# A change to a kernel

A Trainium2 kernel in Tile. Each change is traced through the code before it is run; then its result is given, and at the end why.

## The reference

~~~python
import numpy as np
import jax
import jax.numpy as jnp
def _softmax(x, axis=-1):
    return jax.nn.softmax(x, axis=axis)
def _gelu(x):
    return jax.nn.gelu(x, approximate=True)
def _silu(x):
    return jax.nn.silu(x)
def _sigmoid(x):
    return jax.nn.sigmoid(x)
def _layernorm(x, axis=-1, eps=1e-05):
    m = jnp.mean(x, axis=axis, keepdims=True)
    v = jnp.var(x, axis=axis, keepdims=True)
    return (x - m) / jnp.sqrt(v + eps)
def _scatter_add(tgt, idx, src, axis=0):
    return tgt.at[idx].add(src)
def _segment_sum(src, seg, n):
    return jax.ops.segment_sum(src, seg, n)
kernel_name = 'mk_gnn_resnorm_d1_gnn_r8_8e77fd'
def setup_inputs(seed: int=0):
    np.random.seed(seed)
    _w = jnp.asarray
    def _rec_inputs():
        import jax
        import jax.numpy as jnp
        _gk = jax.random.key(seed)
        x = -0.000202 + 1 * jax.random.normal(jax.random.fold_in(_gk, 1), (12500, 128), jnp.float32)
        _s = jax.random.randint(jax.random.fold_in(_gk, 2), (200000,), 0, 12500, jnp.int32)
        _d = jax.random.randint(jax.random.fold_in(_gk, 3), (200000,), 0, 12500, jnp.int32)
        _loop = jnp.arange(12500, dtype=jnp.int32)
        src = jnp.concatenate([_s, _d, _loop])
        dst = jnp.concatenate([_d, _s, _loop])
        _o = jnp.argsort(dst, stable=True)
        src = src[_o]
        dst = dst[_o]
        edge_attr_64 = -5.3897e-05 + 0.999841 * jax.random.normal(jax.random.fold_in(_gk, 11), (412500, 64), jnp.float32)
        return (x, src, dst, edge_attr_64)
    x, src, dst, edge_attr_64 = _rec_inputs()
    def _L0_gnn_setup():
        import jax, jax.numpy as jnp
        import numpy as np
        N, E, D, DE, H = (6250, 50000, 128, 64, 8)
        EPS = 1e-05
        SLOPE = 0.2
        key = jax.random.key(seed)
        ks = jax.random.split(key, 16)
        def lin(k, fan_in, fan_out):
            return (jax.random.normal(k, (fan_in, fan_out), jnp.float32) / np.sqrt(fan_in)).astype(jnp.float32)
        return {'node_features': jax.random.normal(ks[0], (N, D), jnp.float32), 'edge_features': jax.random.normal(ks[1], (E, DE), jnp.float32), 'Wn': lin(ks[2], D, D), 'bn': jnp.zeros((D,), jnp.float32), 'Wq': lin(ks[3], D, D), 'bq': jnp.zeros((D,), jnp.float32), 'Wk': lin(ks[4], D, D), 'bk': jnp.zeros((D,), jnp.float32), 'Wv': lin(ks[5], D, D), 'bv': jnp.zeros((D,), jnp.float32), 'We': lin(ks[6], DE, D), 'be': jnp.zeros((D,), jnp.float32), 'A1': lin(ks[7], 3 * D, D), 'b1': jnp.zeros((D,), jnp.float32), 'A2': lin(ks[8], D, H), 'b2': jnp.zeros((H,), jnp.float32), 'gamma': jnp.ones((D,), jnp.float32), 'beta': jnp.zeros((D,), jnp.float32), 'edge_index': jax.random.randint(ks[9], (2, E), 0, N, dtype=jnp.int32)}
    _L0_gnn_all = _L0_gnn_setup()
    _L0_gnn_in = {k: v for k, v in _L0_gnn_all.items() if k in ('Wn', 'bn', 'Wq', 'bq', 'Wk', 'bk', 'Wv', 'bv', 'We', 'be', 'A1', 'b1', 'A2', 'b2', 'gamma', 'beta')}
    del _L0_gnn_all
    return {'x': x, 'src': src, 'dst': dst, 'edge_attr_64': edge_attr_64, 'L0_gnn_Wn': _L0_gnn_in['Wn'], 'L0_gnn_bn': _L0_gnn_in['bn'], 'L0_gnn_Wq': _L0_gnn_in['Wq'], 'L0_gnn_bq': _L0_gnn_in['bq'], 'L0_gnn_Wk': _L0_gnn_in['Wk'], 'L0_gnn_bk': _L0_gnn_in['bk'], 'L0_gnn_Wv': _L0_gnn_in['Wv'], 'L0_gnn_bv': _L0_gnn_in['bv'], 'L0_gnn_We': _L0_gnn_in['We'], 'L0_gnn_be': _L0_gnn_in['be'], 'L0_gnn_A1': _L0_gnn_in['A1'], 'L0_gnn_b1': _L0_gnn_in['b1'], 'L0_gnn_A2': _L0_gnn_in['A2'], 'L0_gnn_b2': _L0_gnn_in['b2'], 'L0_gnn_gamma': _L0_gnn_in['gamma'], 'L0_gnn_beta': _L0_gnn_in['beta']}
def reference(x, src, dst, edge_attr_64, L0_gnn_Wn, L0_gnn_bn, L0_gnn_Wq, L0_gnn_bq, L0_gnn_Wk, L0_gnn_bk, L0_gnn_Wv, L0_gnn_bv, L0_gnn_We, L0_gnn_be, L0_gnn_A1, L0_gnn_b1, L0_gnn_A2, L0_gnn_b2, L0_gnn_gamma, L0_gnn_beta):
    import jax
    import jax.numpy as jnp
    def _L0_gnn_ref(node_features, edge_features, Wn, bn, Wq, bq, Wk, bk, Wv, bv, We, be, A1, b1, A2, b2, gamma, beta, edge_index):
        import jax, jax.numpy as jnp
        import numpy as np
        N, E, D, DE, H = (6250, 50000, 128, 64, 8)
        EPS = 1e-05
        SLOPE = 0.2
        num_nodes = node_features.shape[0]
        h = node_features @ Wn + bn
        q = node_features @ Wq + bq
        k = node_features @ Wk + bk
        v = node_features @ Wv + bv
        eh = edge_features @ We + be
        src, tgt = (edge_index[0], edge_index[1])
        attn_in = jnp.concatenate([q[src], k[tgt], eh], axis=-1)
        hmid = jax.nn.leaky_relu(attn_in @ A1 + b1, SLOPE)
        scores = jax.nn.leaky_relu(hmid @ A2 + b2, SLOPE)
        w = jax.nn.softmax(scores.mean(axis=-1), axis=0)
        out = jax.ops.segment_sum(w[:, None] * v[tgt], src, num_segments=num_nodes)
        y = h + out
        mu = y.mean(axis=-1, keepdims=True)
        var = y.var(axis=-1, keepdims=True)
        return gamma * (y - mu) / jnp.sqrt(var + EPS) + beta
    edge_index = jnp.stack([src, dst])
    x = _layernorm(x + _L0_gnn_ref(x, edge_attr_64, L0_gnn_Wn, L0_gnn_bn, L0_gnn_Wq, L0_gnn_bq, L0_gnn_Wk, L0_gnn_bk, L0_gnn_Wv, L0_gnn_bv, L0_gnn_We, L0_gnn_be, L0_gnn_A1, L0_gnn_b1, L0_gnn_A2, L0_gnn_b2, L0_gnn_gamma, L0_gnn_beta, edge_index), axis=-1)
    return x
_drawn_inputs = setup_inputs
def setup_inputs(seed=0):
    import zlib
    import numpy as np
    out = dict(_drawn_inputs(seed))
    spreads = {'L0_gnn_bn': (0.0, 0.1),
     'L0_gnn_bq': (0.0, 0.8),
     'L0_gnn_bk': (0.0, 0.8),
     'L0_gnn_bv': (0.0, 2.0),
     'L0_gnn_be': (0.0, 0.8),
     'L0_gnn_b1': (0.0, 0.8),
     'L0_gnn_b2': (0.0, 0.8),
     'L0_gnn_gamma': (1.0, 0.2),
     'L0_gnn_beta': (0.0, 0.1)}
    factors = {'edge_attr_64': 55.476,
     'L0_gnn_Wq': 64.0,
     'L0_gnn_Wk': 58.138,
     'L0_gnn_Wv': 64.0,
     'L0_gnn_We': 56.515,
     'L0_gnn_A1': 55.839,
     'L0_gnn_A2': 53.817}
    for name, (base, spread) in spreads.items():
        noise = np.random.default_rng([zlib.crc32(name.encode()), seed]).standard_normal(out[name].shape)
        drawn = base * np.exp(spread * noise) if base else spread * noise
        out[name] = jnp.asarray(drawn.astype(out[name].dtype))
    for name, factor in factors.items():
        out[name] = (out[name] * factor).astype(out[name].dtype)
    return out
~~~

## The kernel

This version passes the check below. Parts that the changes do not touch are left out, as marked.

~~~python
from contextlib import ExitStack
import numpy as np
import concourse.bass as bass
import concourse.tile as tile
from concourse import bass_isa, mybir
from concourse._compat import with_exitstack
from concourse.masks import make_identity
FP = mybir.dt.float32
# ... lines 9 to 14 stand in the diff
PSUM = bass.MemoryType.PSUM
DRAM = bass.MemoryType.DRAM
P = 128
D = 128
DE = 64
H = 8
EPS = 1e-5
SLOPE = 0.2
NB = 7
GT = 8
CG = 4
BLKS = 6
MORE = 2
ROWS = 3
# ... lines 29 to 35 stand in the diff
LATE = 3
R = 4
WR = 260
CH = 104
class Plan:
    def __init__(self, n, e, nb, groups):
        self.n, self.e, self.nb, self.groups = n, e, nb, groups
        cut = [groups * c // 403 for c in CUTS] + [groups]
        self.parts = list(zip(cut[:-1], cut[1:]))
        def means(g0, g1):
            return [
                (min(e, g1 * GT * P) - g0 * GT * P) * max(0, -(-(n - b) // nb)) / n
                for b in range(nb)
            ]
        self.tiles = [
            max(-(-int(np.ceil(m + 4.4 * m**0.5)) // P) for m in means(*part))
            for part in self.parts
        ]
        most = max(self.tiles)
        self.cap = most * P
        self.trash = GT * P
        self.rows = nb * self.cap + self.trash
        self.fill = [
            [min(most, -(-int(most * P - m + 4.5 * m**0.5) // P)) for m in means(*part)]
            for part in self.parts[:TABS]
        ]
        self.lo = [[(most - f) * P for f in fill] for fill in self.fill]
        self.gate = max(
            g for g in range(self.parts[0][1])
            if all(m + 4.5 * m**0.5 <= lo for m, lo in zip(means(0, g), self.lo[0]))
        )
    def bounds(self):
        out = []
        first = np.arange(self.nb + 1) * self.cap
        for p in range(NP):
# ... lines 71 to 77 left out
):
    nc = tc.nc
    nb = x.shape[1]
    rows = P * nb
    T = src.shape[1]
    G = T // GT
    HALF = GT * P // 2
    const = ctx.enter_context(tc.tile_pool(name="gconst", bufs=1))
    dram = ctx.enter_context(tc.tile_pool(name="gdram", bufs=1, space=DRAM))
    tq = dram.tile([rows, D], FP, name="tq")
    tk = dram.tile([rows, D], FP, name="tk")
    tv = dram.tile([rows, D], FP, name="tv")
    acc = [dram.tile([rows + P, D], FP, name=f"acc{r}") for r in range(R)]
    srcI = const.tile([P, T], I32)
    nc.sync.dma_start(out=srcI, in_=src)
    nc.vector.tensor_scalar(srcI, srcI, rows - 1, None, op0=ALU.min)
    dstI = const.tile([P, T], I32)
# ... lines 95 to 108 left out
    def row_bcast(ap, n, name):
        t = const.tile([P, n], FP, name=name)
        nc.scalar.dma_start(out=t, in_=ap.to_broadcast([P, n]))
# ... lines 112 to 118 left out
    with tc.tile_pool(name="gprep", bufs=1) as prep, tc.tile_pool(
        name="gnodes", bufs=3
    ) as nodes, tc.tile_pool(name="gpprep", bufs=1, space=PSUM) as pprep, tc.tile_pool(
        name="gpnode", bufs=4, space=PSUM
    ) as pnode:
# ... lines 124 to 137 left out
        for g in range(nb // NB):
            xt = nodes.tile([D, NB, P], FP)
            nc.sync.dma_start(out=xt, in_=xT[:, g * NB : (g + 1) * NB, :])
            ns = nodes.tile([P, 4, NB, D], FP)
            for j in range(NB):
                pn = pnode.tile([P, 4 * D], FP)
                nc.tensor.matmul(pn, xt[:, j, :], Wf, start=True, stop=True)
                nc.vector.tensor_add(
                    ns[:, :, j, :],
# ... lines 147 to 149 left out
            for s, t in enumerate((tq, tk, tv, acc[0][:rows, :])):
                nc.sync.dma_start(
                    out=t.rearrange("(p b) d -> p b d", p=P)[:, g * NB : (g + 1) * NB, :],
                    in_=ns[:, s, :, :],
# ... lines 154 to 164 left out
    with tc.tile_pool(name="gea", bufs=3) as eap, tc.tile_pool(
        name="ggath", bufs=3
    ) as gp, tc.tile_pool(name="ghid", bufs=4) as hp, tc.tile_pool(
        name="gph", bufs=5, space=PSUM
    ) as php, tc.tile_pool(name="gpsc", bufs=2, space=PSUM) as pscp:
        for c0 in range(0, G, CG):
            ng = min(CG, G - c0)
            nt = ng * GT
# ... lines 173 to 212 left out
    t0 = n_edges // P
# ... lines 214 to 231 left out
    with tc.tile_pool(name="gvg", bufs=3) as vp, tc.tile_pool(
        name="gsel", bufs=2 * GT + 2
    ) as sp, tc.tile_pool(name="gscr", bufs=2) as scrp, tc.tile_pool(
        name="gidx", bufs=3
    ) as ip, tc.tile_pool(name="gso", bufs=3) as op_, tc.tile_pool(
        name="gpT", bufs=4, space=PSUM
    ) as pTp, tc.tile_pool(name="gpo", bufs=4, space=PSUM) as pop:
# ... lines 239 to 295 left out
    with tc.tile_pool(name="gfin", bufs=2) as fp, tc.tile_pool(name="gst", bufs=4) as stp:
# ... lines 297 to 312 left out
def first_layer(nc, prep, pprep, WqT, WkT, WeT, Wv, Wn, A1, bq, bk, be, bv, bn, b1):
# ... lines 314 to 322 left out
    for i, b in enumerate((bq, bk, be)):
# ... lines 324 to 329 left out
    nc.sync.dma_start(out=bias[:, 2, :], in_=bv.to_broadcast([P, D]))
    nc.sync.dma_start(out=bias[:, 3, :], in_=bn.to_broadcast([P, D]))
    b1_b = prep.tile([P, D], FP)
    nc.sync.dma_start(out=b1_b, in_=b1.to_broadcast([P, D]))
# ... lines 334 to 344 left out
    for s in range(3):
        nc.tensor.matmul(
            pb, cols[:, s : s + 1].to_broadcast([D, P]), A1s[:, s, :],
# ... lines 348 to 351 left out
def two_norms(nc, fp, stp, y, xs, gamma_b, beta_b, eps, out, norms=None):
# ... lines 353 to 363 left out
    def normed(to, y, mv, rstd):
        if norms is not None:
            off = stp.tile([P, NB], FP)
            nc.vector.scalar_tensor_tensor(
                off, mv[:, :, 0], -1.0, rstd, op0=ALU.mult, op1=ALU.mult
            )
            for j in range(NB):
                norms.activation(
                    to[:, j, :], y[:, j, :], AF.Identity, bias=off[:, j : j + 1],
# ... lines 373 to 375 left out
        for j in range(NB):
            nc.vector.tensor_scalar(
                to[:, j, :], y[:, j, :], mv[:, j, 0:1], rstd[:, j : j + 1],
                op0=ALU.subtract, op1=ALU.mult,
            )
    def wide(b):
        return b.rearrange("p (o d) -> p o d", o=1).to_broadcast([P, NB, D])
# ... lines 383 to 391 left out
    ctx, tc, plan, flag, x, xT, src, dst, dst_g, bounds, xN, ea, WqT, WkT, WeT, Wv, Wn, A1, A2,
    bq, bk, be, bv, bn, b1, b2, gamma, beta, out,
):
    nc = tc.nc
    nb = plan.nb
    T = src.shape[1]
    G = T // GT
    NBK = nb + 1
# ... lines 400 to 406 stand in the diff
    atab = [dram.tile([P, nb, D], FP, name=f"atab{p}") for p in range(NP)]
    rtab = [dram.tile([plan.rows, WR], FP, name=f"rtab{k}") for k in range(TABS)]
    dtab = dram.tile([G, EG], U8, name="dtab")
    stab = dram.tile([G, 1], I32, name="stab")
    ident = const.tile([P, P], FP)
    make_identity(nc, ident)
    identB = const.tile([P, P], BF)
    nc.vector.tensor_copy(identB, ident)
    iotaE = const.tile([P, P, 4], BF)
    nc.gpsimd.iota(iotaE, pattern=[[1, P], [0, 4]], base=0, channel_multiplier=0,
                   allow_small_or_imprecise_dtypes=True)
    iotaP = const.tile([P, 1], FP)
    nc.gpsimd.iota(iotaP, pattern=[[0, 1]], base=0, channel_multiplier=1,
# ... lines 420 to 425 left out
    nc.vector.tensor_reduce(A2s[:, H : H + 1], A2s[:, :H], AX.X, ALU.add)
    for j, part in enumerate((1.0, -1.0)):
        nc.vector.tensor_scalar(
            A2s[:, H + 1 + j : H + 2 + j], A2s[:, H : H + 1], part * SLOPE / (1 - SLOPE), None,
            op0=ALU.mult,
# ... lines 431 to 435 left out
    nc.vector.tensor_reduce(b2_r[:, H : H + 1], b2_r[:, :H], AX.X, ALU.add)
    for j, part in enumerate((1.0, -1.0)):
        nc.vector.tensor_scalar(
            b2_r[:, H + 1 + j : H + 2 + j], b2_r[:, H : H + 1], part * SLOPE / (1 - SLOPE), None,
            op0=ALU.mult,
        )
    nc.vector.memset(b2_r[:, H : H + 1], 0.0)
    b2_d = dram.tile([32, 1], FP, name="b2_d")
# ... lines 444 to 460 left out
    zeros = dram.tile([P, fmax, WR], FP, name="zeros")
# ... lines 462 to 467 left out
    def fill(k, n):
        b, top = 0, plan.tiles[k]
        while b < nb:
# ... lines 471 to 474 left out
            if a < top:
                yield b, m, a, top - a
            b += m
    def fill_top(k, n):
        top, most = plan.tiles[k], plan.cap // P
        if top < most:
            for b in range(0, nb, n):
                yield b, min(n, nb - b), top, most - top
    def fill_piece(k, b, m, a, f, source=None):
        cap = plan.cap
        piece = nc.sync.dma_start(
# ... lines 486 to 490 left out
            .to_broadcast([P, m, f * WR]),
# ... lines 492 to 496 left out
    TM = max(min(2, WIDTH // t) * t for t in plan.tiles)
# ... lines 498 to 504 left out
    ng = nb // NB
# ... lines 506 to 511 left out
    def kv_biased(ns, j, pn):
        nc.vector.tensor_add(
            ns[:, j, :, :], pn[:, : 2 * D].rearrange("p (s d) -> p s d", s=2), bias_kv
# ... lines 515 to 517 left out
    with tc.tile_pool(name="prep", bufs=1) as prep, tc.tile_pool(
        name="pprep", bufs=1, space=PSUM
    ) as pprep, tc.tile_pool(name="pnode", bufs=4, space=PSUM) as pnode:
# ... lines 521 to 527 left out
        ns = prep.tile([P, NB, 2, D], FP, name="ns")
        for j in range(NB):
            kv_biased(ns, j, kv_product(xt, pnode, j))
        skv = prep.tile([P, NB, 3, 2, D], BF, name="skv")
        rest = ns
        for s in range(3):
            nc.vector.tensor_copy(skv[:, :, s, :, :], rest)
            if s < 2:
                less = prep.tile([P, NB, 2, D], FP, name=f"less{s}")
                nc.vector.tensor_tensor(less, rest, skv[:, :, s, :, :], op=ALU.subtract)
                rest = less
        nc.sync.dma_start(out=kv_rows(0), in_=skv.rearrange("p b s t d -> p (b s t d)"))
# ... lines 540 to 545 stand in the diff
    srcl = const.tile([P, T], U8)
    twin = const.tile([P, T], U8)
    start = const.tile([1, G], I32)
    chunks = [(0, min(CH, G))] + [
        (g, min(g + CH // 2, G)) for g in range(CH, G, CH // 2)
    ]
    mm = const.tile([P, 2, len(chunks)], FP)
    nc.vector.memset(mm, 0.0)
    def edges(tmp, c, size):
        g0, g1 = chunks[c]
        m = g1 - g0
        dI = tmp.tile([size, EG], I32, name="dI")
        nc.sync.dma_start(out=dI[:m, :], in_=dst_g[g0:g1, :])
        ts = slice(g0 * GT, g1 * GT)
        sI = tmp.tile([P, size * GT], I32, name="sI")
        nc.sync.dma_start(out=sI[:, : m * GT], in_=src[:, ts])
        yield
        first = tmp.tile([size, 1], FP, name="first")
        nc.vector.tensor_scalar(
            first[:m, :], dI[:m, 0:1], float(nb * P - SPAN - 1), 0.0,
# ... lines 566 to 570 left out
        dl = tmp.tile([size, EG], BF, name="dl")
        nc.vector.tensor_scalar(dl[:m, :], dI[:m, :], first[:m, :], None, op0=ALU.subtract)
        row = tmp.tile([size, 1], I32, name="row")
        nc.vector.tensor_scalar(row[:m, :], first[:m, :], 3.0, None, op0=ALU.mult)
        nc.sync.dma_start(out=stab[g0:g1, :], in_=row[:m, :])
        yield
        nc.vector.tensor_reduce(mm[:m, 0, c : c + 1], dl[:m, :], AX.X, ALU.max)
        yield
        nc.vector.tensor_reduce(mm[:m, 1, c : c + 1], dl[:m, :], AX.X, ALU.min)
        nc.sync.dma_start(out=start[:, g0:g1], in_=stab[g0:g1, :].rearrange("g o -> o g"))
        yield
        q = tmp.tile([P, size * GT], FP, name="q")
        qm, sm = q[:, : m * GT], sI[:, : m * GT]
        nc.vector.tensor_scalar(
            qm, sm, 1.0 / nb, 0.5 / nb - 0.5, op0=ALU.mult, op1=ALU.add
        )
        nc.vector.tensor_scalar(qm, qm, 1.5 * 2.0**23, None, op0=ALU.add)
        nc.vector.tensor_scalar(qm, qm, 1.5 * 2.0**23, None, op0=ALU.subtract)
        yield
        nc.vector.tensor_copy(srcl[:, ts], qm)
        pad = tmp.tile([P, size * GT], FP, name="pad")
        nc.vector.tensor_scalar(
            pad[:, : m * GT], sm, nb * P - 0.5, float(nb), op0=ALU.is_gt, op1=ALU.mult
        )
        yield
        nc.vector.scalar_tensor_tensor(qm, qm, -float(nb), sm, op0=ALU.mult, op1=ALU.add)
# ... lines 597 to 599 left out
        tw = tmp.tile([P, size * GT], BF, name="tw")
        nc.vector.memset(tw, 0.0)
        tg = tw[:, : m * GT].rearrange("p (g t) -> p g t", t=GT)
        for d in range(1, GT):
            if d % 2:
                yield
            same = tmp.tile([P, size, GT], BF, name="same")
            nc.vector.tensor_tensor(
                same[:, :m, d:], bg[:, :, d:], bg[:, :, : GT - d], op=ALU.is_equal
# ... lines 609 to 611 left out
    with tc.tile_pool(name="tmp", bufs=1) as tmp:
        for _ in edges(tmp, 0, CH):
            pass
    def spans():
        lim = const.tile([P, 2], FP)
        for i, (op, most) in enumerate(((ALU.max, SPAN - 1.0), (ALU.min, 0.0))):
            nc.vector.tensor_reduce(lim[:, i : i + 1], mm[:, i, :], AX.X, op)
            sign = 1.0 if op == ALU.max else -1.0
            nc.vector.tensor_scalar(
                bad[:, i : i + 1], lim[:, i : i + 1], sign, -sign * most, op0=ALU.mult, op1=ALU.add
            )
    node = const.tile([P, 1], FP)
    nc.vector.tensor_scalar(node, iotaP, 1.0 / 3, -1.0 / 3, op0=ALU.mult, op1=ALU.add)
    nc.vector.tensor_scalar(node, node, 1.5 * 2.0**23, None, op0=ALU.add)
    nc.vector.tensor_scalar(node, node, 1.5 * 2.0**23, None, op0=ALU.subtract)
    spare = const.tile([P, 1], FP)
    nc.vector.tensor_scalar(
        spare, node, SPAN - 0.5, -512.0, op0=ALU.is_gt, op1=ALU.mult
    )
    nc.vector.tensor_add(node, node, spare)
    above = const.tile([P, P], BF)
# ... lines 633 to 637 left out
    rest = const.tile([P, P], BF)
    nc.vector.tensor_scalar(rest, above, -1.0, 1.0, op0=ALU.mult, op1=ALU.add)
    making = ctx.enter_context(ExitStack())
    def far(name, bufs, **k):
        return making.enter_context(tc.tile_pool(name=name, bufs=bufs, side="right", **k))
# ... lines 643 to 652 left out
    qp = pool("qs", 3)
    slp = pool("sl", 7)
    rowp = pool("row", 2)
    op_ = pool("oht", 3)
# ... lines 657 to 681 left out
    def make(p):
# ... lines 683 to 712 left out
        def onehots(g):
            if g >= G:
                return
            oh = lp.tile([P, 2, NBK, 4], BF)
# ... lines 717 to 731 left out
            for r in (slice(0, 3),) if g + 1 < G or first else (slice(0, 2), slice(2, 3)):
                to = wide[:, r, : 3 * P]
                cols = slice(3 * P * r.start, min(3 * P * r.stop, ids.shape[1]))
                if r.start:
                    to = to[:, :, : cols.stop - cols.start]
# ... lines 737 to 857 left out
        for g in range(g0, g1):
            yield
# ... lines 860 to 865 left out
            yield
            evacuate(g, 0, pk)
            yield
            before(g + 1)
            yield
            pk = rows(g, 2)
            masked(g + 1)
            yield
# ... lines 874 to 878 left out
            yield
        if p == NP - 1:
            ended()
    units = []
    for p, t in enumerate(plan.tiles):
        wide = max(1, min(2, WIDTH // t))
        units += [
            (p, list(range(b, min(b + wide, nb))), t) for b in range(0, nb, wide)
        ]
    NU = len(units)
# ... lines 889 to 896 left out
    def spare_buffer(i):
        j = i - (NU - sum(p == NP - 1 for p, _, _ in units))
        return int(j >= 0 and j % (BLKS + MORE) % (BLKS // MORE + 1) == BLKS // MORE)
    def lags(p, nk):
        L, e = 2 * nk, 1
        turn = 11 if nk > 3 else 12
        if p == NP - 1:
            return last_lags(nk)
        f = L + 4 + 3 * e
        return dict(
# ... lines 907 to 910 left out
            select=f + 1 + e, weigh=f + 3 + e, add=f + 5 + e, total=f + 4 + e + L,
            store=f + 7 + e + L,
        )
    def last_lags(nk):
        L, e = 2 * nk, int(nk > 3)
        turn, f = 12 + e, L + 6 + e
        return dict(
# ... lines 918 to 920 left out
            old=f - 1, lowered=f + 6 + e, select=f + 1 + e, weigh=f + 3 + e, add=f + 5 + e,
            total=f + 4 + e + L, store=f + 7 + e + L,
        )
    def sums_of(bp):
        plans, s0, first, free, done, starts, ends = [], 19, None, ([], []), [], {}, {}
        for p, bs, t in units:
            nt = len(bs) * t
            nk = -(-nt // 4)
            o = lags(p, nk)
            if plans:
                s0 += plans[-1][4]["every"]
            mine = free[spare_buffer(len(plans))]
# ... lines 933 to 935 left out
            s0 = max(s0, load_at + lead - 1)
            if first is not None:
                s0 = max(s0, first - o["maxima"])
            if len(done) > 1:
                s0 = max(s0, done[-2] + 1 - o["heads"])
            load_at = max(load_at, s0 - lead)
            mine.append(s0 + o["total"] - 1)
            done.append(s0 + o["total"])
            first = s0 + o["maxima"] + 2 * nk
            starts.setdefault(p, load_at)
            ends[p] = load_at
            plans.append((nt, nk, s0, load_at, o))
# ... lines 948 to 950 left out
        def load(i):
            p, bs, t = units[i]
            cap, n, m = plan.cap, plans[i][0], len(bs)
            rt = (late["blk"] if spare_buffer(i) else bp).tile([P, TM, WR], FP, name="rt")
            nc.sync.dma_start(
                out=rt[:, :n, :].rearrange("p (u t) w -> p u (t w)", u=m),
                in_=rtab[p % TABS][bs[0] * cap : (bs[0] + m) * cap, :]
                .rearrange("(u c) w -> u c w", u=m)[:, : t * P, :]
                .rearrange("u (p t) w -> p u (t w)", p=P),
            )
# ... lines 961 to 967 stand in the diff
            )
            state[i]["qs"] = qs
        def sources(i):
            st, nt = state[i], plans[i][0]
            st["sl"] = slp.tile([P, TM], BF, name="sl")
            p, bs, t = units[i]
            nc.vector.scalar_tensor_tensor(
                st["sl"][:, :nt], masks[p][:, bs[0] * t : (bs[-1] + 1) * t], -1e30,
                st["rt"][:, :nt, 2 * D], op0=ALU.mult, op1=ALU.add,
            )
        def turn(i):
            st, nt = state[i], plans[i][0]
            st["pT"] = late.get("turn", pscp).tile([P, 4 * P], FP, name="psc")
            nc.tensor.matmul(
                st["pT"][:nt, :P], st["sl"][:, :nt], identB, start=True, stop=True
            )
        def turned(i):
            st, nt = state[i], plans[i][0]
            st["slT"] = scp.tile([TM, P], U8, name="slT")
            nc.vector.tensor_scalar(
                st["slT"][:nt, :], st.pop("pT")[:nt, :P], 0.0, None, op0=ALU.max
            )
        def put(i):
            st, nt = state[i], plans[i][0]
            st["row"] = srow.tile([TM, P], U8, name="row")
            nc.sync.dma_start(out=st["row"][:nt, :], in_=st.pop("slT")[:nt, :])
        def spread(i):
            st, nt = state[i], plans[i][0]
            st["rowB"] = late.get("row", rowp).tile([P, TM * P], U8, name="rowB")
            nc.sync.dma_start(
                out=st["rowB"][:, : nt * P],
                in_=st.pop("row")[:nt, :].rearrange("t e -> (t e)")[None, :]
                .to_broadcast([P, nt * P]),
            )
# ... lines 1002 to 1011 stand in the diff
            turns[0] += 1
            ph = (late["ph"] if late and turns[0] % 4 > 1 else php).tile(
                [D, 4 * P], FP, name="ph"
            )
            for j in range(n):
                nc.tensor.matmul(
                    ph[:, j * P : (j + 1) * P], st["rt"][:, t0 + j, :D], ident,
                    is_transpose=True, start=(j == 0), stop=False,
                )
            t, j0 = units[i][2], t0
# ... lines 1022 to 1031 stand in the diff
                st["hm"][t0 - c] = hp.tile([D, TM * P], FP, name="hm")
            st["ph", k] = ph
        def sloped(i, t0, c, n, k):
            hm = state[i]["hm"][t0 - c][:, c * P : (c + n) * P]
            nc.scalar.activation(hm, state[i]["ph", k][:, : n * P], AF.Copy, scale=SLOPE)
        def leaky(i, t0, c, n, k):
            hm, ph = state[i]["hm"][t0 - c][:, c * P : (c + n) * P], state[i].pop(("ph", k))
            nc.vector.tensor_tensor(hm, ph[:, : n * P], hm, op=ALU.max)
        def slices(m):
            sw = -(-m // 4)
            return sw, [(j, min(sw, m - j)) for j in range(0, m, sw)]
        def scores(i, t0, m):
# ... lines 1044 to 1047 left out
            for q, (j, n) in enumerate(sl):
# ... lines 1049 to 1052 left out
            full = sum(n == sw for _, n in sl)
            st["z"] = psc, [(0, 32 * full, sw)] + [
                (32 * q, 32 * q + 32, n) for q, (_, n) in enumerate(sl) if q >= full
            ]
        def above_zero(i):
            st = state[i]
            psc, pieces = st["z"]
            st["z"] = z = zp_.tile([P, 4 * P], FP, name="z")
            for p0, p1, n in pieces:
# ... lines 1062 to 1064 left out
        def heads(i, t0, m):
# ... lines 1066 to 1070 left out
            for j in range(sw):
                nv = sum(n > j for _, n in sl)
# ... lines 1073 to 1077 left out
        def maxima(i):
            st, nt = state[i], plans[i][0]
            st["S"] = scp.tile([P, TM], FP, name="S")
            nc.vector.scalar_tensor_tensor(
                st["S"][:, :nt], st["sl"][:, :nt], 0.0, st["psS"][:, :nt],
                op0=ALU.min, op1=ALU.add,
            )
            st["mx"] = scp.tile([P, 1], FP, name="mx")
            nc.vector.tensor_reduce(st["mx"], st["S"][:, :nt], AX.X, ALU.max)
        def maximum(i):
            st = state[i]
            psS = st["psS"]
            nc.tensor.matmul(
                psS[:, :P], st.pop("mx").to_broadcast([P, P]), ident, start=True, stop=True
            )
        def reference(i):
# ... lines 1094 to 1096 left out
            nc.vector.tensor_reduce(m1, psS[:, :P], AX.X, ALU.max)
            nc.vector.scalar_tensor_tensor(
                ref[:, u : u + 1], m1, -1.0 / H, ref[:, last[0] : last[0] + 1],
                op0=ALU.mult, op1=ALU.min,
            )
            last[0] = u
        def weights(i):
            st, nt, u = state[i], plans[i][0], i
            st["w"] = scp.tile([P, TM], FP, name="w")
            nc.scalar.activation(
                st["w"][:, :nt], st.pop("S")[:, :nt], AF.Exp, bias=ref[:, u : u + 1],
                scale=1.0 / H, accum_out=sums[:, u : u + 1],
            )
        def select(i, t0, n):
            st = state[i]
            ohs = selp.tile([P, P, 4], BF, name="ohs")
            nc.vector.tensor_tensor(
                ohs[:, :, :n], iotaE[:, :, :n],
                st["sl"][:, t0 : t0 + n].rearrange("p (o t) -> p o t", o=1)
                .to_broadcast([P, P, n]),
                op=ALU.is_equal,
# ... lines 1118 to 1128 left out
        def before_it(i):
            p, bs, _ = units[i]
            if p:
                old = oldp.tile([P, 2, D], FP, name="old")
                nc.sync.dma_start(out=old[:, : len(bs), :], in_=atab[p - 1][:, bs[0] : bs[-1] + 1, :])
                state[i]["old"] = old
        def lowered(i):
            p, bs, _ = units[i]
            here, m = refs[:, bs[0] : bs[-1] + 1], len(bs)
# ... lines 1138 to 1142 left out
            nc.scalar.activation(here, ref[:, i : i + 1].to_broadcast([P, m]), AF.Copy)
        def add(i, t0, n):
            st, t = state[i], units[i][2]
# ... lines 1146 to 1152 left out
        def total(i):
            st, (p, bs, _) = state[i], units[i]
            m, psS = len(bs), st.pop("psS")
# ... lines 1156 to 1161 left out
            old, by = st.pop("old"), st.pop("by")
            for u in range(m):
                nc.vector.scalar_tensor_tensor(
                    st["part"][:, u, :], old[:, u, :], by[:, u : u + 1],
                    psS[:, (1 + u) * P : (2 + u) * P], op0=ALU.mult, op1=ALU.add,
                )
        def store(i):
            p, bs, _ = units[i]
# ... lines 1170 to 1175 stand in the diff
            do(s0 + o["turn"], turn, i)
            do(s0 + o["turned"], turned, i)
# ... lines 1178 to 1186 stand in the diff
                do(s + o["leaky"], leaky, i, c, c, n, k, late=1)
            do(s0 + o["scores"], scores, i, 0, nt)
            do(s0 + o["above"], above_zero, i)
            do(s0 + o["heads"], heads, i, 0, nt)
            do(s0 + o["maxima"], maxima, i)
            do(s0 + o["maximum"], maximum, i, late=1)
            do(s0 + o["reference"], reference, i)
            do(s0 + o["weights"], weights, i)
            do(s0 + o["old"], before_it, i)
            do(s0 + o["lowered"], lowered, i)
            for j, t0 in enumerate(range(0, nt, 4)):
                n = min(4, nt - t0)
                do(s0 + o["select"] + 2 * j, select, i, t0, n)
                do(s0 + o["weigh"] + 2 * j, weigh, i, t0, n)
                do(s0 + o["add"] + 2 * j, add, i, t0, n)
            do(s0 + o["total"], total, i)
            do(s0 + o["store"], store, i)
        tail = plans[NU - sum(p == NP - 1 for p, _, _ in units)][3]
        closing(bp, do, tail, s0 + o["weights"], s0 + o["store"])
        order = lambda at: [(fn, args) for _, fn, args in sorted(at, key=lambda x: x[0])]
        return [order(steps.get(s, [])) for s in range(max(steps) + 1)], [
            max(starts[p] - HOLD, ends[p - 1] + 1) if p else 0 for p in range(NP)
        ]
    def closing(bp, do, s0, s1, s2):
        gb = {}
        def wide(b):
            return b.rearrange("p (o d) -> p o d", o=1).to_broadcast([P, NB, D])
        def three(b, k):
            return b[:, k * NB * D : (k + 1) * NB * D].rearrange("p (b d) -> p b d", d=D)
        def rows_x(g):
# ... lines 1217 to 1219 left out
            nc.sync.dma_start(out=t[:, NB * D : NB * D + D], in_=beta.to_broadcast([P, D]))
# ... lines 1221 to 1226 left out
        def load_gamma():
            gb["gamma"] = late["gamma"].tile([P, D], FP, name="gamma")
            nc.sync.dma_start(out=gb["gamma"], in_=gamma.to_broadcast([P, D]))
        for g in range(ng):
            do(s0 + 24 + 12 * g, rows_x, g)
            do(s0 + 30 + 12 * g, moved, g)
            do(s0 + 34 + 12 * g, put_x, g)
        do(s0 + 30, load_gamma)
# ... lines 1235 to 1242 left out
        def whole():
            gb["zp"] = scp.tile([P, 1], FP, name="zp")
            nc.vector.tensor_mul(gb["zz"], sums, gb["fac"])
            nc.vector.tensor_reduce(gb["zp"], gb["zz"], AX.X, ALU.add)
# ... lines 1247 to 1254 left out
        def scaled_all():
            nc.vector.tensor_scalar(gb["facs"], gb["facs"], gb["rs"], None, op0=ALU.mult)
        def checked(k):
            if k == 0:
                gb["bd"] = scp.tile([P, 1], FP, name="bd")
                nc.vector.tensor_reduce(gb["bd"], bad, AX.X, ALU.max)
# ... lines 1261 to 1264 left out
            else:
                b1x = scp.tile([1, 1], FP, name="b1x")
                nc.vector.tensor_reduce(b1x, gb["pm"][0:1, P : 2 * P], AX.X, ALU.max)
# ... lines 1268 to 1277 left out
        def fetch(st):
            bl = st["bl"]
            rt = bp.tile([P, TM, WR], FP, name="rt").rearrange("p t w -> p (t w)")
            for k, (name, of) in enumerate((("hs", htab), ("part", atab[NP - 1]), ("xs", xtab))):
# ... lines 1282 to 1295 left out
        def diagonals(st):
            t = late["end"].tile([P, 2, 2, WR], FP, name="rec").rearrange("p a b w -> p (a b w)")
            st["dg"] = three(t, 0)
            nc.gpsimd.tensor_mul(
                st["dg"], wide(ident),
                gb["facs"][:, st["bl"]].rearrange("p (b o) -> p b o", o=1)
                .to_broadcast([P, NB, D]),
# ... lines 1303 to 1322 left out
        def stats(st, k):
# ... lines 1324 to 1328 left out
            for n, name in enumerate(("sum", "dif", "rstd", "off")):
# ... lines 1330 to 1332 left out
        def spread(st, k):
# ... lines 1334 to 1336 left out
            nc.vector.scalar_tensor_tensor(dif, dif, 0.25, dif, op0=ALU.mult, op1=ALU.mult)
            nc.vector.tensor_add(st["sum", k], s6[:, :, 1], s6[:, :, 4])
            nc.vector.scalar_tensor_tensor(
                rstd, rstd, 1.0 / D, dif, op0=ALU.mult, op1=ALU.add
# ... lines 1341 to 1343 left out
        def scales(st, k):
            nc.vector.reciprocal(st["rstd", k], st["rstd", k])
            nc.vector.scalar_tensor_tensor(
                st["off", k], st["sum", k], -0.5, st["rstd", k], op0=ALU.mult, op1=ALU.mult
            )
        def normed(st, to, k):
            for j in range(NB):
                nc.scalar.activation(
                    st[to][:, j, :], st["y", k][j], AF.Identity, bias=st["off", k][:, j : j + 1],
# ... lines 1353 to 1356 left out
        groups = [dict(bl=slice(g * NB, (g + 1) * NB)) for g in range(ng)]
        def at(s, t, fn, *args):
            if 0 <= t < ng:
                do(s, fn, groups[t], *args)
        first = s1 + 8
        for t in range(-2, ng + 3):
            s = first + t
            at(s, t + 2, fetch)
            at(s, t + 1, diagonals)
            at(s, t - 1, gained)
            at(s, t + 1, joined)
            at(s, t - 1, added)
            at(s, t, stats, 1)
            at(s, t - 3, scales, 2)
            at(s, t - 3, normed, "o", 2)
            at(s, t, spread, 1)
            at(s, t, root, 1)
            at(s, t - 2, stats, 2)
            at(s, t, scales, 1)
            at(s, t - 2, spread, 2)
            at(s, t, normed, "n1", 1)
            at(s, t - 2, root, 2)
            at(s, t - 3, leave)
    tab_pool = ctx.enter_context(ExitStack())
    xp, np_, tmp = (
        tab_pool.enter_context(tc.tile_pool(name=name, bufs=bufs))
# ... lines 1383 to 1393 stand in the diff
                rest = less
                yield
    def tables():
        jobs = [(True, c) for c in range(1, ng)] + [(False, g) for g in range(ng)]
        xts = {}
        def load_x(i):
            if i < len(jobs):
                kv, g = jobs[i]
# ... lines 1402 to 1406 left out
        yield
        for i, (kv, g) in enumerate(jobs):
            load_x(i + 1)
            xt = xts.pop(i)
            ns = np_.tile([P, NB, 2, D], FP, name=f"ns{i % 2}")
            w, bias = (Wkv, bias_kv) if kv else (Wqh, bias_qh)
            for j in range(NB + 1):
# ... lines 1414 to 1420 left out
                if j:
                    nc.vector.tensor_tensor(
                        ns[:, j - 1, :, :].rearrange("p s d -> p (s d)"), before[:, : 2 * D],
                        bias.rearrange("p s d -> p (s d)"), op=ALU.add,
                    )
                yield
            sp = np_.tile([P, NB, 3, 2, D], BF, name="sp")
            if kv:
                yield from parts3([sp[:, :, s, :, :] for s in range(3)], ns, 2)
                nc.sync.dma_start(
                    out=kv_rows(g), in_=sp.rearrange("p b s t d -> p (b s t d)")
# ... lines 1432 to 1441 stand in the diff
                    out=qtab[:, bl, :], in_=sq.rearrange("p b s o d -> p b (s o d)")
                )
            yield
    def later():
        for c in range(1, len(chunks)):
            yield from edges(tmp, c, CH // 2)
            yield
    def covered():
        most = np_.tile([1, G], FP, name="most")
        g = 0
        while g < G:
            h = g
            while h < G and ready.get(h, ng) == ready.get(g, ng):
                h += 1
            nc.vector.memset(most[:, g:h], float(3 * NB * P * ready.get(g, ng) - P))
            g = h
        nc.vector.tensor_tensor(most, start, most, op=ALU.subtract)
        nc.vector.tensor_reduce(bad[0:1, 2 + 2 * NP : 3 + 2 * NP], most, AX.X, ALU.max)
    with tc.manual_schedule():
        done = 0
        for p in range(NP + 1):
            a = make(p) if p < NP else iter(())
            na = 6 * (plan.parts[p][1] - plan.parts[p][0]) if p < NP else 0
            if p == 1:
                steps, starts = sums_of(pool("blk", BLKS))
            if p == NP:
# ... lines 1468 to 1475 left out
            until = 0 if p == 0 else starts[p] if p < NP else len(steps)
            n0 = na * 9 // 10
            fills = []
            if p == 0:
                i0 = 0
                for k, i1 in enumerate((6 * plan.gate - 12, n0)):
                    pieces = list(fill(k, 2))
                    fills += [
                        (i0 + (i1 - i0) * j // len(pieces), (k, *piece))
                        for j, piece in enumerate(pieces)
                    ]
                    i0 = i1
            if 0 < p <= TABS:
                pieces = list(fill_top(p - 1, 2))
                fills = [
                    (na // 8 + na * j // (2 * len(pieces)), (p - 1, *piece, zeros))
                    for j, piece in enumerate(pieces)
                ]
            fills = fills[::-1]
            tabs, made, nt = tables() if p == 0 else iter(()), 0, 1 + (2 * ng - 1) * (NB + 7)
            more, sent, ne = later() if p == 0 else iter(()), 0, 11 * (len(chunks) - 1)
            for i, _ in enumerate(a):
                while fills and fills[-1][0] <= i:
                    fill_piece(*fills.pop()[1])
                while made < nt and made * n0 < i * nt:
# ... lines 1501 to 1513 left out
            for _ in tabs:
                pass
            for _ in more:
# ... lines 1517 to 1521 left out
def kernel_body(tc, n, n_edges, x, xT, src, dst, dst_g, bounds, xN, *rest):
    nc = tc.nc
    plan = Plan(n, n_edges, x.shape[1], src.shape[1] // GT)
    with tc.tile_pool(name="flag", bufs=1) as fpool:
        flag = fpool.tile([1, 1], I32)
# ... lines 1527 to 1532 left out
def kernel(**inputs):
    import concourse.bacc as bacc
    from concourse.bass_utils import run_bass_kernel_spmd as run
# ... lines 1536 to 1538 left out
    nb = -(-n // (P * NB)) * NB
# ... lines 1540 to 1584 left out
~~~

## The check

Each version is built for the chip and then run in the instruction-level simulator with its race detector on. The run must end, and the outputs must be finite and agree with the reference within bounds. A version can fail by a data race, a semaphore race, a deadlock, NaN or inf, wrong values, a read of memory that it has not written, or a refusal by the build. The simulator fills memory that was never written with NaN and refuses most reads of bytes that still belong to an earlier tile. Tile gives a tile its slot at its first write; tiles of one tag take their slots in the order in which the code first writes them, while other ready work may be reordered; a deadlock over slots is found when the kernel is built.

## Change 1, to the kernel above

~~~diff
--- before.py
+++ after.py
@@ -9,6 +9,7 @@
 BF = mybir.dt.bfloat16
 I32 = mybir.dt.int32
 U8 = mybir.dt.uint8
+HF = mybir.dt.float16
 AF = mybir.ActivationFunctionType
 ALU = mybir.AluOpType
 AX = mybir.AxisListType
@@ -29,7 +30,7 @@
 XA = 3
 SPAN = 42
 NP = 6
-CUTS = 0, 73, 146, 219, 281, 343
+CUTS = 0, 62, 135, 208, 281, 343
 TABS = 2
 WIDTH = 14
 HOLD = 7
@@ -400,7 +401,7 @@
     EG = GT * P
     const = ctx.enter_context(tc.tile_pool(name="const", bufs=1))
     dram = ctx.enter_context(tc.tile_pool(name="dram", bufs=1, space=DRAM))
-    qtab = dram.tile([P, nb, 3 * D], BF, name="qtab")
+    qtab = dram.tile([P, nb, 2 * D], HF, name="qtab")
     kvtab = dram.tile([nb * P, 6 * D], BF, name="kvtab")
     htab = dram.tile([P, nb, D], FP, name="htab")
     xtab = dram.tile([P, nb, D], FP, name="xtab")
@@ -540,6 +541,7 @@
         nc.vector.tensor_copy(WeS, We_)
         for to, of in ((Wqh, W), (bias_qh, bias)):
             nc.vector.tensor_copy(to, of[:, 0:4:3, :])
+    power = const.tile([P, nb], FP)
     bad = const.tile([P, 4 + 2 * NP], FP)
     nc.vector.memset(bad, -1.0)
     blk = const.tile([P, T], BF)
@@ -961,7 +963,7 @@
             state[i] = dict(rt=rt, hm={}, oh={}, sel={})
         def load_q(i):
             bs = units[i][1]
-            qs = qp.tile([P, 2, 3, D], BF, name="qs")
+            qs = qp.tile([P, 2, 2, D], HF, name="qs")
             nc.sync.dma_start(
                 out=qs[:, : len(bs), :, :].rearrange("p b s d -> p b (s d)"),
                 in_=qtab[:, bs[0] : bs[-1] + 1, :],
@@ -1002,10 +1004,13 @@
         def onehot(i, t0, n, k):
             st = state[i]
             st["oh"][k] = op_.tile([P, 4 * P], BF, name="ohT")
-            nc.vector.tensor_scalar(
-                st["oh"][k][:, : n * P], st["rowB"][:, t0 * P : (t0 + n) * P], iotaP, None,
-                op0=ALU.is_equal,
-            )
+            _, bs, t = units[i]
+            for u in range(t0 // t, (t0 + n - 1) // t + 1):
+                a, b = max(t0, u * t), min(t0 + n, (u + 1) * t)
+                nc.vector.tensor_scalar(
+                    st["oh"][k][:, (a - t0) * P : (b - t0) * P], st["rowB"][:, a * P : b * P],
+                    iotaP, power[:, bs[u] : bs[u] + 1], op0=ALU.is_equal, op1=ALU.mult,
+                )
         def hidden(i, t0, c, n, k):
             st = state[i]
             oh = st["oh"].pop(k)
@@ -1022,10 +1027,10 @@
             while j0 < t0 + n:
                 j1 = min(t0 + n, (j0 // t + 1) * t)
                 cols = slice((j0 - t0) * P, (j1 - t0) * P)
-                for s in range(3):
+                for s in range(2):
                     nc.tensor.matmul(
                         ph[:, cols], st["qs"][:, j0 // t, s, :], oh[:, cols], start=False,
-                        stop=(s == 2 and j1 == t0 + n),
+                        stop=(s == 1 and j1 == t0 + n),
                     )
                 j0 = j1
             if c == 0:
@@ -1170,6 +1175,12 @@
             nc.sync.dma_start(
                 out=atab[p][:, bs[0] : bs[-1] + 1, :], in_=state.pop(i)["part"][:, : len(bs), :]
             )
+        def pieces(i):
+            _, bs, t = units[i]
+            per_block = [u * t + c for u in range(len(bs)) for c in range(0, t, 4)]
+            nt, nk = plans[i][:2]
+            at = (per_block if len(per_block) == nk else list(range(0, nt, 4))) + [nt]
+            return list(zip(at[:-1], at[1:]))
         for i, (nt, nk, s0, load_at, o) in enumerate(plans):
             do(load_at, load, i)
             do(s0 + o["sources"], sources, i)
@@ -1178,9 +1189,8 @@
             do(s0 + o["turned"], put, i)
             do(s0 + o["spread"], spread, i)
             do(s0 + o["q"], load_q, i)
-            for k in range(nk):
-                c = 4 * k
-                n, s = min(4, nt - c), s0 + 2 * k
+            for k, (c, c1) in enumerate(pieces(i)):
+                n, s = c1 - c, s0 + 2 * k
                 do(s + o["onehot"], onehot, i, c, n, k)
                 do(s, hidden, i, c, c, n, k)
                 do(s + o["sloped"], sloped, i, c, c, n, k, late=1)
@@ -1383,11 +1393,34 @@
         for name, bufs in (("xq", 2), ("nq", 1), ("eq", 1))
     )
     empties(np_)
+    def powers(g, q):
+        most = power[:, g * NB : (g + 1) * NB]
+        less = np_.tile([P, NB], FP, name="least")
+        nc.vector.tensor_reduce(most, q, AX.X, ALU.max)
+        nc.vector.tensor_reduce(less, q, AX.X, ALU.min)
+        yield
+        nc.vector.scalar_tensor_tensor(
+            most, less, -1.0, most, op0=ALU.mult, op1=ALU.max
+        )
+        nc.vector.tensor_scalar(most, most, 2.0**-70, None, op0=ALU.max)
+        bits = most.bitcast(I32)
+        nc.vector.tensor_scalar(bits, bits, 0x7F800000, None, op0=ALU.bitwise_and)
+        inv = np_.tile([P, NB], FP, name="inverse")
+        nc.vector.tensor_scalar(
+            inv.bitcast(I32), bits, -1.0, float((254 + 14) << 23), op0=ALU.mult, op1=ALU.add
+        )
+        nc.vector.tensor_scalar(most, most, 2.0**-14, None, op0=ALU.mult)
+        yield
+        nc.vector.tensor_tensor(
+            q, q, inv.rearrange("p (b o) -> p b o", o=1).to_broadcast([P, NB, D]), op=ALU.mult
+        )
+        yield
     def parts3(to, rest, half):
-        for s in range(3):
+        most = len(to) - 1
+        for s in range(most + 1):
             nc.scalar.activation(to[s], rest, AF.Copy)
             yield
-            if s < 2:
+            if s < most:
                 less = np_.tile([P, NB, 2, D], FP, name=f"less{s}")
                 less = less[:, :, :half, :]
                 nc.vector.tensor_tensor(less, rest, to[s], op=ALU.subtract)
@@ -1432,10 +1465,9 @@
                 )
                 made_rows[0] = g + 1
             else:
-                sq = sp.rearrange("p b s t d -> p (b s t d)")[:, : NB * 3 * D].rearrange(
-                    "p (b s o d) -> p b s o d", b=NB, s=3, o=1
-                )
-                yield from parts3([sq[:, :, s, :, :] for s in range(3)], ns[:, :, 0:1, :], 1)
+                sq = np_.tile([P, NB, 2, 1, D], HF, name="sq")
+                yield from powers(g, ns[:, :, 0, :])
+                yield from parts3([sq[:, :, s, :, :] for s in range(2)], ns[:, :, 0:1, :], 1)
                 bl = slice(g * NB, (g + 1) * NB)
                 nc.sync.dma_start(out=htab[:, bl, :], in_=ns[:, :, 1, :])
                 nc.sync.dma_start(
~~~

### Trace

1. The diff, in order.
 - `HF` names float16.
 - `CUTS` becomes 0, 62, 135, 208, 281, 343. It moves `Plan.parts`, `tiles`, `fill`, `lo` and the `rtab` fills.
 - `qtab` becomes `[P, nb, 2*D]` fp16.
 - `power`, a const tile `[P, nb]` fp32, is new.
 - `qs` becomes `[P, 2, 2, D]` fp16.
 - `onehot` multiplies by `power` per block.
 - `hidden` runs two q matmuls instead of three.
 - `pieces(i)` replaces the cuts at `4*k`.
 - `powers` is new, with tags `least` and `inverse`; `parts3` takes its length from `to`.
 - The q job writes a new tile `sq` in `np_`.

2. Plan numbers. n = 12500, nb = 98, and 403 groups of 1024 edges. Parts hold 62, 73, 73, 73, 62 and 60 groups. For 62: m = 63488·128/12500 = 650.1, plus 4.4·25.5 gives 762, so 6 tiles. For 73: 765.5 + 121.7 = 887, so 7 tiles. The last part: 627 + 110 = 738, so 6. `tiles` = [6,7,7,7,6,6], `cap` = 896, same as before. Random counts stay about 4.6 deviations under capacity.

3. Do the fills of table 0 cover every slot that part 0 reads? `fill[0]` = ceil(360/128) = 3, so `lo` = 512, and the low estimate of a block is 650 − 115 = 535, above 512. `fill(0, 2)` has `top` = 6 and covers tiles 4 and 5; part 0 reads `[: t * P]`, 768 rows. Nothing unwritten is read. `gate`: at g = 40, 419.4 + 92.2 = 511.6, under 512, so gate = 40. The fills go out for i below 6·40 − 12 = 228, before group 40 begins near 240.

4. Part 2 reuses `rtab[0]` with 7 tiles. Who writes tile 6 of each block? `fill_top(0, 2)` now yields 49 pieces `(b, 2, 6, 1)`, where it formerly yielded none. They run at p = 1, from i = 54 to about 273, with `zeros` as source. Part 0's loads run in p = 1 too but stop at row 768 of each block, so the bytes are disjoint. Part 2 scatters only at p = 2. For k = 1, `top` = 7 = `most` and the list is empty; the division by `len(pieces)` is never evaluated. The dependency lines inside `fill_piece` are left out. The tile-6 writes are disjoint from part 0's printed load range.

5. Table production. A q job now yields (NB+1) + 3 from `powers` + 3 from `parts3` + 1 = NB+8, while `nt` counts NB+7. Does a q row go missing? The kv jobs come first and keep NB+7, so `made_rows` and `ready` keep their rate; n0 is 372·9//10 = 334, so they advance faster per group. The surplus of ng = 14 steps is drained by `for _ in tabs: pass`. `qtab` is read only by `load_q`, whose steps are built at p = 1. Closed.

6. Chunk 0 covers groups 0 to 103, part 0 needs 62, and `later` is drained the same way by `for _ in more`. Nothing is missing.

7. `powers` by numbers. `most` = max(−min, max) = |q|max, floored at 2^-70, so the biased exponent E ≥ 57. The AND with 0x7F800000 is raw-bit; the Trainium skill's page on DVE scalar operands says such an immediate is a raw pattern and AND is exact. Then `bits`·(−1) + (268<<23): both values are a small integer times 2^23, hence exact in fp32 even beyond 2^24. The result (268−E)<<23 is at most 211<<23, under 2^31, so int32 holds it. Its float value is 2^(14−e). Scaled q lies in magnitude below 2^15, under fp16's maximum. `power` = 2^e·2^-14 is the exact inverse. No inf, no zero divide.

8. Precision. The first fp16 part leaves at most 8 of 2^14; the second leaves about 2^-9 to 2^-8. That is near 2^-22 of the row maximum, close to three bf16 parts. `power` is a power of two and exact in bf16's exponent range.

9. Is the scaling attached to the right index? `ns` has node on partition and block on the free axis; `power[:, g*NB:(g+1)*NB]` keeps this. In `hidden` the contraction runs over partition, with `qs[p, d]` against `oh[p, e]`, and `oh` = (rowB == p)·`power[p, bs[u]]`. The inverse lands on the same row and block. Masked slots become node 0 through `max` with 0, whose power is finite.

10. Operand legality. `iotaP` and `power` are both fp32 `[P,1]`, as the two pointer scalars must share a dtype. The matmul takes fp16 stationary and bf16 moving, both 2-byte; the Trainium skill does not say that the two must match. The output `ph` is fp32 in one 2 KiB bank. `to[s]` and `sq` are written by ScalarE in SBUF, which is free of the PSUM write rule. The in-place `q` multiply has identical input and output patterns.

11. `pieces`. t = 7, two blocks: nk = 4 and per-block starts [0,4,7,11], ends 4,7,11,14. t = 6: nt = 12, nk = 3, per-block has 4 entries, so the fallback is [0,4,8]; piece 4..8 gives `onehot` u = 0 for 4..6 and u = 1 for 6..8, both written. Every column that `hidden` reads in `oh` is written. `hm[0]` is made at c = 0 and later pieces fill `c*P:(c+n)*P`. `len(pieces(i))` equals nk each time, so the step times for scores hold. Name clash: `above_zero` binds its own local `pieces`, and the schedule's `pieces` is in another scope.

12. PSUM flags. The first transpose has `start=(j == 0)`, the rest are False; two q matmuls per block accumulate, and the stop falls on s = 1 of the last block. The group count is unchanged.

13. `np_` has bufs 1: `sq` is written by ScalarE, read by the subtract and by the DMA to `qtab`, and the next job's first write waits for that DMA. No circular wait: of the tiles in `np_` the DMA reads only `sq`, and it is written ahead of the next job's first write. In q jobs `sp` is obtained but never written, so it takes no slot.

14. Space. `sq` adds 7·2·128·2 = 3584 bytes, `power` 392, `least` and `inverse` 28 each before padding; `qs` saves 3·512 = 1536. Net growth is about 2.5 KB, and the total cannot be formed from the printed pools.

15. Weighing. No printed line gives a certain fault. The riskiest new access is part 2's read of tile 6 in `rtab[0]`, closed by `fill_top(p - 1, 2)` at p = 1; the new scaling closes through the exact exponent arithmetic. What remains is unseen space and the hidden ordering lines of `fill_piece`. The forecast is that the version passes.

Verdict before the run: it passes the check (chance of passing: 79 in 100).

### Result

The version passed the check.

## Why change 1 passed

A near version produced NaN or inf:

~~~text
NonfiniteError: sq_3254 has 113953 nonfinite elements, 99.359130859375%
~~~

From that version to this one:

~~~diff
--- before.py
+++ after.py
@@ -39,5 +39,4 @@
 WR = 260
 CH = 104
-UP = 4096.0
 class Plan:
     def __init__(self, n, e, nb, groups):
@@ -543,6 +542,6 @@
         for to, of in ((Wqh, W), (bias_qh, bias)):
             nc.vector.tensor_copy(to, of[:, 0:4:3, :])
-            nc.vector.tensor_scalar(to[:, 0, :], to[:, 0, :], UP, None, op0=ALU.mult)
-    bad = const.tile([P, 4 + 2 * NP + 2 * ng], FP)
+    power = const.tile([P, nb], FP)
+    bad = const.tile([P, 4 + 2 * NP], FP)
     nc.vector.memset(bad, -1.0)
     blk = const.tile([P, T], BF)
@@ -1005,9 +1004,12 @@
         def onehot(i, t0, n, k):
             st = state[i]
-            st["oh"][k] = op_.tile([P, 4 * P], HF, name="ohT")
-            nc.vector.tensor_scalar(
-                st["oh"][k][:, : n * P], st["rowB"][:, t0 * P : (t0 + n) * P], iotaP, 1 / UP,
-                op0=ALU.is_equal, op1=ALU.mult,
-            )
+            st["oh"][k] = op_.tile([P, 4 * P], BF, name="ohT")
+            _, bs, t = units[i]
+            for u in range(t0 // t, (t0 + n - 1) // t + 1):
+                a, b = max(t0, u * t), min(t0 + n, (u + 1) * t)
+                nc.vector.tensor_scalar(
+                    st["oh"][k][:, (a - t0) * P : (b - t0) * P], st["rowB"][:, a * P : b * P],
+                    iotaP, power[:, bs[u] : bs[u] + 1], op0=ALU.is_equal, op1=ALU.mult,
+                )
         def hidden(i, t0, c, n, k):
             st = state[i]
@@ -1392,4 +1394,26 @@
     )
     empties(np_)
+    def powers(g, q):
+        most = power[:, g * NB : (g + 1) * NB]
+        less = np_.tile([P, NB], FP, name="least")
+        nc.vector.tensor_reduce(most, q, AX.X, ALU.max)
+        nc.vector.tensor_reduce(less, q, AX.X, ALU.min)
+        yield
+        nc.vector.scalar_tensor_tensor(
+            most, less, -1.0, most, op0=ALU.mult, op1=ALU.max
+        )
+        nc.vector.tensor_scalar(most, most, 2.0**-70, None, op0=ALU.max)
+        bits = most.bitcast(I32)
+        nc.vector.tensor_scalar(bits, bits, 0x7F800000, None, op0=ALU.bitwise_and)
+        inv = np_.tile([P, NB], FP, name="inverse")
+        nc.vector.tensor_scalar(
+            inv.bitcast(I32), bits, -1.0, float((254 + 14) << 23), op0=ALU.mult, op1=ALU.add
+        )
+        nc.vector.tensor_scalar(most, most, 2.0**-14, None, op0=ALU.mult)
+        yield
+        nc.vector.tensor_tensor(
+            q, q, inv.rearrange("p (b o) -> p b o", o=1).to_broadcast([P, NB, D]), op=ALU.mult
+        )
+        yield
     def parts3(to, rest, half):
         most = len(to) - 1
@@ -1443,11 +1467,5 @@
             else:
                 sq = np_.tile([P, NB, 2, 1, D], HF, name="sq")
-                for k, op in enumerate((ALU.max, ALU.min)):
-                    c = 4 + 2 * NP + 2 * g + k
-                    nc.vector.tensor_reduce(bad[:, c : c + 1], ns[:, :, 0, :], AX.XY, op)
-                    nc.vector.tensor_scalar(
-                        bad[:, c : c + 1], bad[:, c : c + 1], 1.0 - 2 * k, -65000.0,
-                        op0=ALU.mult, op1=ALU.add,
-                    )
+                yield from powers(g, ns[:, :, 0, :])
                 yield from parts3([sq[:, :, s, :, :] for s in range(2)], ns[:, :, 0:1, :], 1)
                 bl = slice(g * NB, (g + 1) * NB)
~~~

The easiest place to break is the narrowing of q to fp16 in `sq`. Here `yield from powers(g, ns[:, :, 0, :])` runs first. It reduces each node's largest magnitude to its power of two 2^e and multiplies the row by 2^(14-e), so every scaled value stays below 2^15, inside fp16's finite range (up to 65504). `onehot` multiplies by `power`, which is 2^(e-14) and exact in bf16, so the scale cancels in the matmul.

The near version instead multiplied the q columns of weight and bias by `UP = 4096.0` for every node. With the test's factors on `L0_gnn_Wq` and `L0_gnn_A1`, the projected q has a standard deviation of roughly 2000, or about 8 million after `UP`. Only about 0.6% of such values fit in fp16. The message reports 113953 nonfinite elements, 99.359%, of 114688, which is 128·7·128: one part of `sq`. It names `sq` but not the part; likely it is the first `AF.Copy`. The `bad` columns with `-65000.0` only recorded the excess and did not stop the conversion.

The deciding rule is fp16's range together with the check's ban on nonfinite values. The message shows the result, and the code supplies the scale.

The trace in hindsight. The forecast was right. Step 7 decided it, with the bound below 2^15 and the exact inverse; step 9 tied the inverse to the right node and block.
Step 4, "from i = 54 to about 273": the last of the 49 pieces is due at 54 + 438·48//98 = 268.
Step 8, "about 2^-9 to 2^-8" and "near 2^-22": a residual of at most 8 rounds with error at most 2^-9, which is 2^-23 of 2^14.
Step 4 left the ordering lines of `fill_piece` open, step 10 the mixed fp16 and bf16 matmul, step 14 the space total. The pass settles them for this build and simulator; on the chip, not run.

To carry over. When a table is narrowed to fp16 with a scale, compute the largest scaled value from the test's actual factors and compare it with 65504. Then check that the exact inverse is applied for the same node and block.
